# Reordering the per-slot pipeline: first-norm, transpose, scan, output and routing pieces across the vector, tensor, scalar and pool engines

A Trainium2 kernel in raw Bass, reviewed for correctness before it was run.

## The reference

~~~python
import numpy as np
import jax
import jax.numpy as jnp
def _softmax(x, axis=-1):
    return jax.nn.softmax(x, axis=axis)
def _gelu(x):
    return jax.nn.gelu(x, approximate=True)
def _silu(x):
    return jax.nn.silu(x)
def _sigmoid(x):
    return jax.nn.sigmoid(x)
def _layernorm(x, axis=-1, eps=1e-05):
    m = jnp.mean(x, axis=axis, keepdims=True)
    v = jnp.var(x, axis=axis, keepdims=True)
    return (x - m) / jnp.sqrt(v + eps)
def _scatter_add(tgt, idx, src, axis=0):
    return tgt.at[idx].add(src)
def _segment_sum(src, seg, n):
    return jax.ops.segment_sum(src, seg, n)
kernel_name = 'mk_adaln_d1_jaxref_r4_ecb777'
def setup_inputs(seed: int=0):
    np.random.seed(seed)
    _w = jnp.asarray
    def _L0_attn_setup():
        import jax, jax.numpy as jnp
        import numpy as np
        D = 256
        INNER = 384
        S = 16
        K = 3
        BATCH = 4
        L = 1024
        key = jax.random.key(seed)
        ks = jax.random.split(key, 8)
        x = jax.random.normal(ks[0], (BATCH, L, D), jnp.float32)
        ln_w = jnp.ones((D,), jnp.float32)
        ln_b = jnp.zeros((D,), jnp.float32)
        W_in = (jax.random.normal(ks[1], (D, 2 * INNER), jnp.float32) / np.sqrt(D)).astype(jnp.float32)
        conv_w = (jax.random.normal(ks[2], (INNER, K), jnp.float32) * 0.3).astype(jnp.float32)
        A = (-0.5 * jnp.eye(S) + 0.02 * jax.random.normal(ks[3], (S, S), jnp.float32)).astype(jnp.float32)
        Bm = (jax.random.normal(ks[4], (S, INNER), jnp.float32) / np.sqrt(INNER)).astype(jnp.float32)
        Cm = (jax.random.normal(ks[5], (INNER, S), jnp.float32) / np.sqrt(INNER)).astype(jnp.float32)
        W_out = (jax.random.normal(ks[6], (INNER, D), jnp.float32) / np.sqrt(INNER)).astype(jnp.float32)
        return dict(x=x, ln_w=ln_w, ln_b=ln_b, W_in=W_in, conv_w=conv_w, A=A, Bm=Bm, Cm=Cm, W_out=W_out)
    _L0_attn_in = _L0_attn_setup()
    def _L0_ffn_setup():
        import jax, jax.numpy as jnp
        import numpy as np
        B, T, C, H, E, MIN_E = (4, 512, 256, 128, 16, 2)
        IS_CAUSAL = False
        def _forward(hidden_states, sim_matrix, gates, q_proj, k_proj, v_proj, o_proj):
            b, t, c = hidden_states.shape
            n = b * t
            x = hidden_states.reshape(n, c)
            xn = x / jnp.maximum(jnp.linalg.norm(x, axis=-1, keepdims=True), 1e-12)
            sn = sim_matrix / jnp.maximum(jnp.linalg.norm(sim_matrix, axis=0, keepdims=True), 1e-12)
            logits = xn @ sn - jax.nn.sigmoid(gates)
            gated = jax.nn.relu(logits)
            hard = (gated > 0).astype(gated.dtype)
            mask = gated + jax.lax.stop_gradient(hard - gated)
            inactive = jnp.sum(hard, axis=1) == 0
            _, fb_idx = jax.lax.top_k(logits, MIN_E)
            fb = jnp.zeros((n, logits.shape[1]), gated.dtype).at[jnp.arange(n)[:, None], fb_idx].set(1.0)
            put = jax.lax.stop_gradient(inactive[:, None].astype(gated.dtype) * fb)
            mask = mask * (1.0 - put) + put
            masked = jnp.where(mask > 0, gated, -jnp.inf)
            w = jax.nn.softmax(masked, axis=-1)
            def moe_proj(p):
                y = jnp.einsum('nc,ech->neh', x, p)
                return jnp.einsum('ne,neh->nh', w, y)
            q = moe_proj(q_proj).reshape(b, t, -1)
            k = moe_proj(k_proj).reshape(b, t, -1)
            v = moe_proj(v_proj).reshape(b, t, -1)
            h = q.shape[-1]
            scores = jnp.einsum('bth,bsh->bts', q, k) / jnp.sqrt(jnp.asarray(h, q.dtype))
            if IS_CAUSAL and t > 1:
                causal = jnp.tril(jnp.ones((t, t), bool))
                scores = jnp.where(causal[None], scores, -jnp.inf)
            attn = jax.nn.softmax(scores, axis=-1)
            o = jnp.einsum('bts,bsh->bth', attn, v).reshape(n, h)
            z = jnp.einsum('ne,nh->enh', w, o)
            out = jnp.einsum('enh,ehc->nc', z, o_proj)
            return out.reshape(b, t, c)
        key = jax.random.key(seed)
        ks = jax.random.split(key, 6)
        lim_qkv = float(np.sqrt(6.0 / (C + H)))
        inp = {'hidden_states': jax.random.normal(ks[0], (B, T, C), jnp.float32), 'sim_matrix': jax.random.normal(ks[1], (C, E), jnp.float32), 'gates': jnp.zeros((E,), jnp.float32), 'q_proj': jax.random.uniform(ks[2], (E, C, H), jnp.float32, -lim_qkv, lim_qkv), 'k_proj': jax.random.uniform(ks[3], (E, C, H), jnp.float32, -lim_qkv, lim_qkv), 'v_proj': jax.random.uniform(ks[4], (E, C, H), jnp.float32, -lim_qkv, lim_qkv), 'o_proj': jax.random.uniform(ks[5], (E, H, C), jnp.float32, -lim_qkv, lim_qkv)}
        return inp
    _L0_ffn_in = _L0_ffn_setup()
    _L0_c = _w((lambda *s: np.random.randn(*s).astype(np.float32) * 0.05)(1, 256))
    _L0_wmod = _w((lambda *s: np.random.randn(*s).astype(np.float32) * 0.05)(256, 6 * 256) * 256 ** (-0.5))
    _d = {'L0_attn_x': _L0_attn_in['x'], 'L0_attn_ln_w': _L0_attn_in['ln_w'], 'L0_attn_ln_b': _L0_attn_in['ln_b'], 'L0_attn_W_in': _L0_attn_in['W_in'], 'L0_attn_conv_w': _L0_attn_in['conv_w'], 'L0_attn_A': _L0_attn_in['A'], 'L0_attn_Bm': _L0_attn_in['Bm'], 'L0_attn_Cm': _L0_attn_in['Cm'], 'L0_attn_W_out': _L0_attn_in['W_out'], 'L0_ffn_sim_matrix': _L0_ffn_in['sim_matrix'], 'L0_ffn_gates': _L0_ffn_in['gates'], 'L0_ffn_q_proj': _L0_ffn_in['q_proj'], 'L0_ffn_k_proj': _L0_ffn_in['k_proj'], 'L0_ffn_v_proj': _L0_ffn_in['v_proj'], 'L0_ffn_o_proj': _L0_ffn_in['o_proj'], 'L0_c': _L0_c, 'L0_wmod': _L0_wmod}
    _x0 = _d['L0_attn_x']
    _d['L0_attn_x'] = jax.random.normal(jax.random.fold_in(jax.random.key(seed), 1), (1, 4096, 256), dtype=_x0.dtype)
    del _x0
    return _d
def reference(L0_attn_x, L0_attn_ln_w, L0_attn_ln_b, L0_attn_W_in, L0_attn_conv_w, L0_attn_A, L0_attn_Bm, L0_attn_Cm, L0_attn_W_out, L0_ffn_sim_matrix, L0_ffn_gates, L0_ffn_q_proj, L0_ffn_k_proj, L0_ffn_v_proj, L0_ffn_o_proj, L0_c, L0_wmod):
    def _L0_attn_ref(x, ln_w, ln_b, W_in, conv_w, A, Bm, Cm, W_out):
        import jax, jax.numpy as jnp
        import numpy as np
        D = 256
        INNER = 384
        S = 16
        K = 3
        BATCH = 4
        L = 1024
        seq = x.shape[1]
        mu = x.mean(-1, keepdims=True)
        var = ((x - mu) ** 2).mean(-1, keepdims=True)
        h = (x - mu) * jax.lax.rsqrt(var + 1e-05) * ln_w + ln_b
        proj = h @ W_in
        data, gate = (proj[..., :INNER], proj[..., INNER:])
        xp = jnp.pad(data, ((0, 0), (K - 1, 0), (0, 0)))
        conv = sum((xp[:, j:j + seq, :] * conv_w[:, j] for j in range(K)))
        u = jax.nn.silu(conv)
        M = jnp.eye(S, dtype=x.dtype) + A.T
        Bu = jnp.einsum('bti,si->tbs', u, Bm)
        def step(state, bu_t):
            s = state @ M + bu_t
            return (s, s)
        init = jnp.zeros((x.shape[0], S), x.dtype)
        _, states = jax.lax.scan(step, init, Bu)
        y = jnp.einsum('tbs,is->bti', states, Cm)
        out = jax.nn.sigmoid(gate) * y @ W_out
        return x + out
    def _L0_ffn_ref(hidden_states, sim_matrix, gates, q_proj, k_proj, v_proj, o_proj):
        import jax, jax.numpy as jnp
        import numpy as np
        B, T, C, H, E, MIN_E = (4, 512, 256, 128, 16, 2)
        IS_CAUSAL = False
        def _forward(hidden_states, sim_matrix, gates, q_proj, k_proj, v_proj, o_proj):
            b, t, c = hidden_states.shape
            n = b * t
            x = hidden_states.reshape(n, c)
            xn = x / jnp.maximum(jnp.linalg.norm(x, axis=-1, keepdims=True), 1e-12)
            sn = sim_matrix / jnp.maximum(jnp.linalg.norm(sim_matrix, axis=0, keepdims=True), 1e-12)
            logits = xn @ sn - jax.nn.sigmoid(gates)
            gated = jax.nn.relu(logits)
            hard = (gated > 0).astype(gated.dtype)
            mask = gated + jax.lax.stop_gradient(hard - gated)
            inactive = jnp.sum(hard, axis=1) == 0
            _, fb_idx = jax.lax.top_k(logits, MIN_E)
            fb = jnp.zeros((n, logits.shape[1]), gated.dtype).at[jnp.arange(n)[:, None], fb_idx].set(1.0)
            put = jax.lax.stop_gradient(inactive[:, None].astype(gated.dtype) * fb)
            mask = mask * (1.0 - put) + put
            masked = jnp.where(mask > 0, gated, -jnp.inf)
            w = jax.nn.softmax(masked, axis=-1)
            def moe_proj(p):
                y = jnp.einsum('nc,ech->neh', x, p)
                return jnp.einsum('ne,neh->nh', w, y)
            q = moe_proj(q_proj).reshape(b, t, -1)
            k = moe_proj(k_proj).reshape(b, t, -1)
            v = moe_proj(v_proj).reshape(b, t, -1)
            h = q.shape[-1]
            scores = jnp.einsum('bth,bsh->bts', q, k) / jnp.sqrt(jnp.asarray(h, q.dtype))
            if IS_CAUSAL and t > 1:
                causal = jnp.tril(jnp.ones((t, t), bool))
                scores = jnp.where(causal[None], scores, -jnp.inf)
            attn = jax.nn.softmax(scores, axis=-1)
            o = jnp.einsum('bts,bsh->bth', attn, v).reshape(n, h)
            z = jnp.einsum('ne,nh->enh', w, o)
            out = jnp.einsum('enh,ehc->nc', z, o_proj)
            return out.reshape(b, t, c)
        return _forward(hidden_states, sim_matrix, gates, q_proj, k_proj, v_proj, o_proj)
    x = L0_attn_x
    mod = (_silu(L0_c) @ L0_wmod).reshape(L0_c.shape[0], 6, 1, -1)
    sa, ca, ga, sb, cb, gb = (mod[:, 0], mod[:, 1], mod[:, 2], mod[:, 3], mod[:, 4], mod[:, 5])
    ga = (2 * (ga >= 0) - 1) * jnp.maximum(jnp.abs(ga), 0.25)
    gb = (2 * (gb >= 0) - 1) * jnp.maximum(jnp.abs(gb), 0.25)
    h = _layernorm(x, axis=-1) * (1 + ca) + sa
    x = x + ga * _L0_attn_ref(h, L0_attn_ln_w, L0_attn_ln_b, L0_attn_W_in, L0_attn_conv_w, L0_attn_A, L0_attn_Bm, L0_attn_Cm, L0_attn_W_out)
    h = _layernorm(x, axis=-1) * (1 + cb) + sb
    x = x + gb * _L0_ffn_ref(h, L0_ffn_sim_matrix, L0_ffn_gates, L0_ffn_q_proj, L0_ffn_k_proj, L0_ffn_v_proj, L0_ffn_o_proj)
    return x
_drawn_inputs = setup_inputs
def setup_inputs(seed=0):
    import zlib
    import numpy as np
    out = dict(_drawn_inputs(seed))
    spreads = {'L0_attn_ln_w': (1.0, 0.6), 'L0_attn_ln_b': (0.0, 0.8), 'L0_ffn_gates': (0.0, 0.8)}
    factors = {'L0_attn_W_in': 5.616,
     'L0_attn_conv_w': 5.661,
     'L0_attn_Bm': 4.931,
     'L0_attn_Cm': 4.936,
     'L0_attn_W_out': 4.845,
     'L0_ffn_sim_matrix': 8.0,
     'L0_ffn_q_proj': 8.0,
     'L0_ffn_k_proj': 8.0,
     'L0_ffn_v_proj': 8.0,
     'L0_ffn_o_proj': 8.0}
    for name, (base, spread) in spreads.items():
        noise = np.random.default_rng([zlib.crc32(name.encode()), seed]).standard_normal(out[name].shape)
        drawn = base * np.exp(spread * noise) if base else spread * noise
        out[name] = jnp.asarray(drawn.astype(out[name].dtype))
    for name, factor in factors.items():
        out[name] = (out[name] * factor).astype(out[name].dtype)
    return out
~~~

## The kernel before

This version passed the check below.

Parts that the change does not touch are left out, as marked.

~~~python
from contextlib import ExitStack
import concourse.bass as bass
from concourse import mybir
F32 = mybir.dt.float32
F32R = mybir.dt.float32r
ALU = mybir.AluOpType
ACT = mybir.ActivationFunctionType
AX_X = mybir.AxisListType.X
def adaln_block_kernel(nc, x, ln_w, ln_b, w_in, conv_w, a_mat, a_mat_t, bm_t, cm_t, w_out,
                       sim, gates, q_proj, k_proj, v_proj, o_proj, cond, wmod, out):
    P = 128
    N, C = x.shape
    KC = C // P
    INNER = w_in.shape[1] // 2
    FI = INNER // P
    S = a_mat.shape[0]
    TAPS = conv_w.shape[1]
    E, _, H = q_proj.shape
    BT = 512
    TT = BT // P
    NB = N // BT
    NT = N // P
    KG = N // BT
    H3 = 3 * H
    SCALE = float(H) ** -0.5
    assert NB * S == P and NB % 2 == 0 and NB >= 4 and FI == 3 and KC == 2 and TT == 4 and E == 16
    assert H == P
    GT = BT * S // P
    SCAN = BT.bit_length() - 1
    X2_COLS = TT * C
    x2_dram = nc.dram_tensor("x2_scratch", (N, C), F32).ap()
    qk_dram = nc.dram_tensor("qk_scratch", (P, 2, N), F32).ap()
    v_dram = nc.dram_tensor("v_scratch", (N, H), F32).ap()
    bu_dram = nc.dram_tensor("bu_scratch", (NB, P, GT), F32).ap()
    st_dram = nc.dram_tensor("state_scratch", (2, NB, P, GT), F32).ap()
# ... lines 36 to 64 left out
    with ExitStack() as whole:
        def alloc(stack):
            def sb(name, shape, dt=F32):
                return stack.enter_context(nc.sbuf_tensor(name, shape, dt))
            return sb
        def sem(name):
            return whole.enter_context(nc.semaphore(name))
# ... lines 72 to 79 left out
        ps = whole.enter_context(nc.psum_tensor("ps", [P, 8, 512], F32))
# ... lines 81 to 104 left out
        h2 = carve([TT, C])
        x2 = carve([TT, C])
        gy = carve([FI, BT])
        h2t = carve([KC, BT])
# ... lines 109 to 119 left out
        WIN_COLS, XT_COLS = KC * 2 * INNER, KC * BT
# ... lines 121 to 134 left out
        pad = 4 * S
        powers = sb("powers", [P, SCAN, pad + P])
        wrap = sb("wrap", [P, P])
        minus_half = sb("minus_half", [P, TT])
# ... lines 139 to 159 left out
        scan_s = [sb("scan_a", [P, GT]), sb("scan_b", [P, GT])]
        carry = sb("carry", [P, 1])
        s_parts = sb("s_parts", [P, 2, GT], F32R)
        st_parts = sb("st_parts", [3 * S, BT], F32R)
# ... lines 164 to 196 left out
        mod_ready = sem("mod_ready")
        parts_ready = sem("parts_ready")
        colnorm_mm = sem("colnorm_mm")
        col_ss = sem("col_ss")
# ... lines 201 to 207 left out
        n2_transposed = sem("n2_transposed")
        ht_ready = sem("ht_ready")
        ht_lo_ready = sem("ht_lo_ready")
        proj_mm = sem("proj_mm")
# ... lines 212 to 233 left out
        out_mm = sem("out_mm")
        x2_ready = sem("x2_ready")
        h2_ready = sem("h2_ready")
        pool_b = sem("pool_b")
# ... lines 238 to 249 left out
        moe_mm = sem("moe_mm")
        moe_acc = sem("moe_acc")
        qk_mm = sem("qk_mm")
        qk_ready = sem("qk_ready")
        qk_out = [sem("qk_out0"), sem("qk_out1")]
        v_out = [sem("v_out0"), sem("v_out1")]
        kv_in = [sem(f"kv_in{g}") for g in range(NB)]
        q_in = sem("q_in")
        q_hi_ready = sem("q_hi_ready")
        k_hi_ready = sem("k_hi_ready")
        max_mm = sem("max_mm")
        max_red = sem("max_red")
        h_scaled = sem("h_scaled")
        win_free = sem("win_free")
        STEPS = TT * E
        MOE_BANKS, QK_BANK = 4, 7
        X0, X1, X2 = 4, 5, 6
        DVE_A, DVE_B, POOL_A, POOL_B = 5, 25, 2, 2
        N_PARAMS = 13
        MAX_FROM, MAX_EARLY = 6, TT * (KG - 1)
        PE_SCAN, PE_TRANSPOSE_N2, PE_Y, PE_OUT, PE_PROJECT = 1, 12, 16, 20, 22
        PE_TRANSPOSE_H2, PE_LOGITS, PE_BU = 36, 40, 46
        DVE_PIECES = {
            0: ("norm", 0), 1: ("carry", 0), 2: ("scan", 0), 3: ("norm", 1), 4: ("norm", 2), 5: ("norm", 3),
            6: ("norm", 4), 10: ("norm", 5),
            18: ("gate", 0), 21: ("x2", 0), 22: ("x2", 1), 23: ("x2", 2), 24: ("x2", 3), 26: ("conv", 0),
            27: ("x2", 4), 28: ("x2", 5), 30: ("x2", 6), 32: ("conv", 1), 34: ("conv", 2),
        }
        def tiles(i, p, t=0, n=1):
            return bass.ds(i * (2 * TT) + p * TT + t, n)
        def apart(eng):
            eng.sem_inc(carriers, 1)
        def pw_m(k, shift=0):
            return powers[:, k, pad - S * shift:pad - S * shift + P]
        with nc.Block() as block:
            @block.sync
            def _(sp):
                xv = tok_view(x)
                sp.dma_start(xt, xv[:, 0:TT, :]).then_inc(x_in, 16)
                cm_rows = [(cm_ld[n * S:(n + 1) * S, :], cm_t) for n in range(3)]
                params = [
                    (c_col[:], cond),
                    (wmod_ld, wmod.rearrange("(k p) n -> p k n", p=P)),
                    (lnw[:], ln_w),
                    (lnb[:], ln_b),
                    (win, w_in.rearrange("(k p) n -> p k n", p=P)),
                    (simt, sim.rearrange("(k p) e -> p k e", p=P)),
# ... lines 297 to 331 left out
                def x2_store(i, p):
                    sp.wait_ge(x2_ready, upto(i, p, 1, 1))
                    sp.dma_start(tok_view(x2_dram)[:, tiles(i, p, 0, TT), :], x2).then_inc(x2_out, 16)
                def x_load(i, p):
                    sp.wait_ge(r_ready, upto(i, p, 1, 0))
# ... lines 337 to 385 left out
            def _(pool):
# ... lines 387 to 401 left out
                def inv_std(i, p, n):
# ... lines 403 to 405 left out
                    nc.gpsimd.tensor_tensor(rs[:, n], var_eps[:, n], minus_half[:], ALU.pow).then_inc(rs_ready, 1)
                def first_norms(i, p):
                    link_a.block(i, p)
                    inv_std(i, p, 0)
                    inv_std(i, p, 1)
                def low_hidden(i, p):
                    pool.wait_ge(ht_ready, upto(i, p, 1, 1))
                    nc.gpsimd.tensor_tensor(xt_lo[1 - p], ht, xt_hi[1 - p].bitcast(F32), ALU.subtract
                                            ).then_inc(ht_lo_ready, 1)
# ... lines 415 to 420 left out
                def residual(i, p):
                    pool.wait_ge(n2_ready, upto(i, p, 1, 1))
                    ga = modv[:, 2:3, :].to_broadcast([P, TT, C])
                    nc.gpsimd.tensor_tensor(hb, hb, ga, ALU.mult).then_inc(h_scaled, 1)
                    wait(pool, x2_out, upto(i, p, 16, 0))
                    wait(pool, h2_ready, upto(i, p, 1, 0))
                    pool.wait_ge(h_scaled, upto(i, p, 1, 1))
                    nc.gpsimd.tensor_tensor(x2, xt, hb, ALU.add).then_inc(r_ready, 1)
                def conv_out(i, p):
                    pool.wait_ge(csig_ready, upto(i, p, 1, 1))
                    nc.gpsimd.tensor_tensor(sg, sg, cv, ALU.mult).then_inc(u_ready, 1)
                def row_norms(i, p):
                    pool.wait_ge(sumsq_ready, upto(i, p, 1, 1))
                    wait(pool, w_ready, upto(i, p, 1, 0))
                    apart(pool)
                    link_b.done(nc.gpsimd.tensor_scalar(sumsq[:], sumsq[:], 1e-24, None, ALU.max))
                    link_b.wait()
                    nc.gpsimd.tensor_tensor(inv_norm[:], sumsq[:], minus_half[:], ALU.pow
                                            ).then_inc(inv_norm_ready, 1)
                    pool.wait_ge(h2t_ready, upto(i, p, 1, 1))
                    nc.gpsimd.tensor_tensor(xt_lo[p], h2t, xt_hi[p].bitcast(F32), ALU.subtract
                                            ).then_inc(xlo_ready, 1)
                def first_half(i, p):
                    first_norms(i, p)
                    low_hidden(i, p)
                first_half(0, 0)
                pool.wait_ge(win_free, 1)
                residual(0, 0)
                conv_out(0, 0)
                def pieces(ahead, c, a):
                    if ahead >= 2:
                        first_half(*a)
                    second_norm(*c)
                    row_norms(*c)
                    if ahead >= 2:
                        conv_out(*a)
                        residual(*a)
                pieces(2, (0, 0), (0, 1))
                def slot(i, p, ahead):
                    if ahead:
                        pieces(ahead, following(i, p), (i + 1, p))
                slots(pool, slot)
            @block.scalar
            def _(act):
                act.wait_ge(params_in, 16 * N_PARAMS)
                nc.scalar.activation(c_sig[:], c_col[:], ACT.Sigmoid).then_inc(sig_ready, 1)
                nc.scalar.activation(sig_gates[:], sig_gates[:], ACT.Sigmoid).then_inc(sig_ready, 1)
                nc.scalar.copy(win_hi, win).then_inc(win_hi_ready, 1)
                nc.scalar.copy(cm_parts[:], cm_ld).then_inc(cm_hi_ready, 1)
                act.wait_ge(pool_const, 1)
                nc.scalar.copy(ones_r[:], ones_f[0:1, :])
                def split_w(e0, e1):
                    for e in range(e0, e1):
                        act.wait_ge(w_in_sem[e % 2], 16 * 3 * (e // 2 + 1))
                        nc.scalar.copy(w_hi[:, :, e], wst[:, e % 2]).then_inc(w_hi_ready, 1)
                def hidden(i, p):
                    act.wait_ge(n2_transposed, upto(i, p, 1, 1))
                    wait(act, moe_mm, upto(i, p, STEPS, -2 * STEPS))
                    for k in range(KC):
                        nc.scalar.activation(ht[:, k], ps[:, X1 + k, :], ACT.Identity,
                                             bias=lnb[:, k:k + 1], scale=lnw[:, k:k + 1])
                        ins = nc.scalar.activation(xt_hi[1 - p][:, k], ps[:, X1 + k, :], ACT.Identity,
                                                   bias=lnb[:, k:k + 1], scale=lnw[:, k:k + 1])
                    ins.then_inc(ht_ready, 1)
                def project_out(i, p, first=False):
                    wait(act, conv_ready, upto(i, p, 1, 0))
# ... lines 487 to 522 left out
                def x_parts(i, p):
# ... lines 524 to 527 left out
                    wait(act, moe_mm, upto(i, p, STEPS, -STEPS))
                    if not (isinstance(i, int) and 2 * i + p == NB - 1):
                        act.wait_ge(proj_mm, upto(i, p, 2 * FI, 4 * FI))
                    nc.scalar.copy(xt_hi[p], src).then_inc(h2t_ready, 1)
                def exp(i, p):
                    act.wait_ge(shifted_ready, upto(i, p, 1, 1))
                    nc.scalar.activation(shifted[:], shifted[:], ACT.Exp).then_inc(exp_ready, 1)
                def evacuate(i, p, t):
                    act.wait_ge(qk_mm, upto(i, p, TT, t + 1))
                    wait(act, qk_out[t % 2], upto(i, p, 16 * TT // 2, 16 * (t // 2)))
                    nc.scalar.copy(qk_st[:, t % 2], ps[:, QK_BANK, 0:2 * P].rearrange("p (a n) -> p a n", a=2)
                                   ).then_inc(qk_ready, 1)
                    act.wait_ge(qk_ready, upto(i, p, TT, t + 1))
                    cols = bass.ds(i * (2 * BT) + p * BT + t * P, P)
                    act.dma_start(qk_dram[:, :, cols], qk_st[:, t % 2]).then_inc(qk_out[t % 2], 16)
                    act.dma_start(v_dram[cols, :], acc[:, t % 2, 2 * H:]).then_inc(v_out[t % 2], 16)
                act.wait_ge(pool_const, 2)
                split_w(0, 1)
                hidden(0, 0)
                project_out(0, 0, first=True)
                conv_sigmoid(0, 0)
                split_w(1, 4)
                bu_store(0, 0)
                def pieces(ahead, c, a, tile):
                    if ahead >= 2:
                        hidden(*a)
                    tile(0)
                    if ahead >= 2:
                        project_out(*a)
                    row_squares(*c)
                    tile(1)
                    x_parts(*c)
                    if ahead >= 2:
                        conv_sigmoid(*a)
                        bu_store(*a)
                    exp(*c)
                    tile(2)
                    tile(3)
                pieces(2, (0, 0), (0, 1), lambda t: split_w(4 + 3 * t, 7 + 3 * t))
                def slot(i, p, ahead):
                    if ahead:
                        pieces(ahead, following(i, p), (i + 1, p), lambda t: evacuate(i, p, t))
                    else:
                        act.wait_ge(q_in, 16)
                        act.wait_ge(moe_mm, (NB - 1) * STEPS)
                        nc.scalar.copy(q_hi[:, 0], q_st[:, 0]).then_inc(q_hi_ready, 1)
                        for t in range(TT):
                            for g in (2 * t, 2 * t + 1):
# ... lines 576 to 585 left out
            def _(dve):
# ... lines 587 to 627 left out
                nc.vector.tensor_tensor(cm_parts[third, :], cm_ld[third, :], cm_parts[third, :].bitcast(F32),
                                        ALU.subtract).then_inc(parts_ready, 1)
                dve.wait_ge(mod_ready, 1)
                link, more = Link(dve, dve_a, DVE_A), Link(dve, dve_b, DVE_B)
# ... lines 632 to 693 left out
                def carry_in(i, p):
                    dve.wait_ge(scan_in, upto(i, p, 16, 16))
                    dve.wait_ge(carry_mm, upto(i, p, 1, 0))
                    tt(scan_s[0][0:S, 0:1], scan_s[0][0:S, 0:1], ps[0:S, X0, P:P + 1], ALU.add
                       ).then_inc(carry_added, 1)
                def scan_step(k, i, p):
                    if k == 0 and isinstance(i, int) and i == 0 and p == 0:
                        dve.wait_ge(scan_in, 16)
                    dve.wait_ge(scan_mm, upto(i, p, SCAN, k + 1))
                    tt(scan_s[(k + 1) % 2][:], scan_s[k % 2][:], ps[:, X0, (k % 2) * GT:(k % 2 + 1) * GT], ALU.add
                       ).then_inc(scan_add, 1)
                def state_parts(i, p):
                    dve.wait_ge(scan_add, upto(i, p, SCAN, SCAN))
                    wait(dve, st_out, upto(i, p, 32, 0))
                    nc.vector.tensor_copy(s_parts[:, 0], scan_s[SCAN % 2][:]).then_inc(s_hi_ready, 1)
                    dve.wait_ge(s_hi_ready, upto(i, p, 1, 1))
                    tt(s_parts[:, 1], scan_s[SCAN % 2][:], s_parts[:, 0].bitcast(F32), ALU.subtract
                       ).then_inc(s_parts_ready, 1)
                def gate_times_y(i, p):
# ... lines 713 to 718 left out
                def x2_piece(n, i, p):
# ... lines 720 to 725 left out
                    elif n == 1:
                        dve.wait_ge(r_ready, upto(i, p, 1, 1))
                        more.wait()
                        tt(x2, x2, h2, ALU.add).then_inc(x2_ready, 1)
                    elif n == 2:
                        dve.wait_ge(x2_ready, upto(i, p, 1, 1))
                        for t in range(TT):
                            ins = nc.vector.bn_stats(bst[:, 2, t], x2[:, t])
                        op(ins)
                    elif n == 3:
# ... lines 736 to 740 left out
                    elif n == 4:
                        dve.wait_ge(rs2_ready, upto(i, p, 1, 1))
                        op(normalize(h2, x2, 2))
                    elif n == 5:
                        more.wait()
# ... lines 746 to 749 left out
                def wide(a):
                    return a.to_broadcast([P, TT, E])
                def route_piece(n, i, p):
                    link = more
                    if n == 0:
# ... lines 755 to 813 left out
                    else:
                        link.wait()
                        nc.vector.tensor_copy(w_all[:, tiles(i, p, 0, TT), :], w_cur[:, p]).then_inc(w_ready, 1)
                X2_PIECES, ROUTE_PIECES = 7, 11
                def piece(n, kind, c, a, ahead):
                    if kind == "norm" and ahead >= 2:
                        norm_piece(n, *a)
                    elif kind == "conv" and ahead >= 2:
                        conv_piece(n, *a)
                    elif kind == "carry":
                        carry_in(*c)
                    elif kind == "gate":
                        gate_times_y(*c)
                    elif kind == "x2":
                        x2_piece(n, *c)
                    elif kind == "route":
                        route_piece(n, *c)
                def max_piece(n):
                    g, t = divmod(n, TT)
# ... lines 833 to 839 left out
                ins.then_inc(sn_ready, 1)
                for k in range(1, SCAN):
                    dve.wait_ge(pow_mm, k)
                    nc.vector.tensor_copy(powers[:, k, pad:], ps[:, QK_BANK, 0:P])
# ... lines 844 to 849 left out
                norm_piece(1, 0, 1)
                for k in range(SCAN):
                    scan_step(k, 0, 0)
                state_parts(0, 0)
                for n in range(2, 6):
# ... lines 855 to 864 left out
                split_w(7, 10)
                for n in range(ROUTE_PIECES):
                    route_piece(n, 0, 0)
                split_w(10, E)
                def slot(i, p, ahead):
                    c, a = following(i, p), (i + 1, p)
                    dve.wait_ge(w_ready, upto(i, p, 1, 1))
                    for s in range(STEPS):
                        t, e = divmod(s, E)
                        dve.wait_ge(moe_mm, upto(i, p, STEPS, s + 1))
                        src, w, dst = ps[:, s % MOE_BANKS, 0:H3], w_cur[:, p, t, e:e + 1], acc[:, t % 2]
                        if e == 0:
                            wait(dve, qk_mm, upto(i, p, TT, t - 1))
                            wait(dve, v_out[t % 2], upto(i, p, 16 * TT // 2, 16 * (t // 2)))
                            ts(dst, src, w, None, ALU.mult).then_inc(moe_acc, 1)
                        else:
                            dve.wait_ge(moe_acc, upto(i, p, STEPS, s))
                            nc.vector.scalar_tensor_tensor(out=dst, in0=src, scalar=w, in1=dst,
                                                           op0=ALU.mult, op1=ALU.add).then_inc(moe_acc, 1)
                        if ahead:
                            if s in DVE_PIECES:
                                kind, n = DVE_PIECES[s]
                                piece(n, kind, c, a, ahead)
                            if PE_SCAN + 1 <= s < PE_SCAN + 1 + SCAN:
                                scan_step(s - PE_SCAN - 1, *c)
                            if s == PE_SCAN + 1 + SCAN:
                                state_parts(*c)
                            if s >= PE_LOGITS + 4 and s - PE_LOGITS - 4 < ROUTE_PIECES:
                                route_piece(s - PE_LOGITS - 4, *c)
                        elif s >= MAX_FROM and (s - MAX_FROM) % 2 == 1 and (s - MAX_FROM) // 2 < MAX_EARLY:
                            max_piece((s - MAX_FROM) // 2)
                slots(dve, slot)
            @block.tensor
            def _(pe):
                pe.wait_ge(pre_dve, 3)
                for b in range(3):
                    for k in range(KC):
                        ins = nc.tensor.matmul(ps[:, X0 + b, :], c_bc[:, k, :], wmod_ld[:, k, b * BT:(b + 1) * BT],
                                               start=(k == 0), stop=(k == KC - 1))
                ins.then_inc(mod_mm, 1)
                pe.wait_ge(pool_const, 2)
                for k in range(KC):
                    ins = nc.tensor.matmul(ps[:, QK_BANK, 0:E], ones_f[:], sim_sq[:, k, :],
                                           start=(k == 0), stop=(k == KC - 1))
                ins.then_inc(colnorm_mm, 1)
                def n2_transposes(i, p):
                    pe.wait_ge(n2_ready, upto(i, p, 1, 1))
                    for k in range(KC):
                        for t in range(TT):
                            ins = nc.tensor.transpose(ps[:, X1 + k, t * P:(t + 1) * P],
                                                      n2[:, t, k * P:(k + 1) * P], ident[:])
                    ins.then_inc(n2_transposed, 1)
                def project(f, i, p):
                    if f == 0:
                        pe.wait_ge(ht_lo_ready, upto(i, p, 1, 1))
                        wait(pe, x2_ready, upto(i, p, 1, 0))
                    wait(pe, proj_evac, upto(i, p, 2 * FI, f - 2))
                    cols = slice(f * P, (f + 1) * P)
                    for k in range(KC):
                        for n, (a, b) in enumerate(((win_hi, xt_hi), (win_hi, xt_lo), (win_lo, xt_hi))):
                            ins = nc.tensor.matmul(ps[:, X0 + (f + 2) % 3, :], a[:, k, cols], b[1 - p][:, k, :],
                                                   start=(k == 0 and n == 0), stop=(k == KC - 1 and n == 2))
                    ins.then_inc(proj_mm, 1)
                def input_term(i, p):
                    pe.wait_ge(u_ready, upto(i, p, 1, 1))
                    pe.wait_ge(proj_evac, upto(i, p, 2 * FI, 2 * FI))
                    wait(pe, h2t_ready, upto(i, p, 1, 0))
                    for f in range(FI):
                        ins = nc.tensor.matmul(ps[0:S, X1, :], bmt[:, f, :], sg[:, f, :],
                                               start=(f == 0), stop=(f == FI - 1))
                    ins.then_inc(bu_mm, 1)
                def carry_piece(i, p):
                    pe.wait_ge(w_ready, upto(i, p, 1, 0))
                    pe.wait_ge(s_parts_ready, upto(i, p, 1, 0))
                    nc.tensor.matmul(ps[0:S, X0, P:P + 1], powers[:, 0, pad + P - S:pad + P],
                                     scan_s[SCAN % 2][:, GT - 1:GT], start=True, stop=True).then_inc(carry_mm, 1)
                def scan_piece(k, i, p, first=False):
                    d = 1 << k
                    if k:
                        pe.wait_ge(scan_add, upto(i, p, SCAN, k))
                    elif first:
                        pe.wait_ge(scan_in, 16)
                    else:
                        pe.wait_ge(carry_added, upto(i, p, 1, 0))
                    src, dst = scan_s[k % 2], ps[:, X0, (k % 2) * GT:(k % 2 + 1) * GT]
                    if d < GT:
                        nc.tensor.matmul(dst[:, d:GT], pw_m(k), src[:, 0:GT - d], start=True, stop=True)
                        ins = nc.tensor.matmul(dst[:, 0:d], pw_m(k, 1), src[:, GT - d:GT], start=True, stop=True)
                    else:
                        ins = nc.tensor.matmul(dst, pw_m(k, d // GT), src[:], start=True, stop=True)
                    ins.then_inc(scan_mm, 1)
                def y_piece(i, p, ahead):
                    pe.wait_ge(st_in, upto(i, p, 48, 48))
                    pe.wait_ge(bu_ready, upto(i, p, 1, 1))
                    if ahead >= 2:
                        pe.wait_ge(ht_ready, upto(i, p, 1, 2))
                    for f in range(FI):
                        ins = nc.tensor.matmul(ps[:, X0 + f, :], cm_parts[:, f * P:(f + 1) * P], st_parts[:],
                                               start=True, stop=True)
                    ins.then_inc(y_mm, 1)
                def out_piece(i, p):
                    pe.wait_ge(gy_ready, upto(i, p, 1, 1))
                    for t in range(TT):
                        dst = ps[:, X0 + t // 2, (t % 2) * C:(t % 2 + 1) * C]
                        for f in range(FI):
                            ins = nc.tensor.matmul(dst, gy[:, f, t * P:(t + 1) * P], wout[:, f, :],
                                                   start=(f == 0), stop=(f == FI - 1))
                    ins.then_inc(out_mm, 1)
                def h2_transposes(i, p):
                    pe.wait_ge(h2_ready, upto(i, p, 1, 1))
                    if not (isinstance(i, int) and 2 * i + p == NB - 1):
                        pe.wait_ge(proj_evac, upto(i, p, 2 * FI, 4 * FI))
                    for k in range(KC):
                        for t in range(TT):
                            ins = nc.tensor.transpose(ps[:, X1 + k, t * P:(t + 1) * P],
                                                      h2[:, t, k * P:(k + 1) * P], ident[:])
# ... lines 981 to 998 left out
                    if n >= 2:
                        pe.wait_ge(max_red, n - 1)
                    nc.tensor.matmul(ps[:, X0 + n % 2, :], q_hi[:, 0, t * P:(t + 1) * P], k_hi[:, g * BT:(g + 1) * BT],
                                     start=True, stop=True).then_inc(max_mm, 1)
                pe.wait_ge(mod_ready, 1)
                n2_transposes(0, 0)
                pe.wait_ge(win_free, 1)
                for f in range(2 * FI):
                    project(f, 0, 0)
                pe.wait_ge(col_ss, 1)
                for k in range(1, SCAN):
                    pe.wait_ge(pow_ready, k)
                    m, mt = powers[:, k - 1, pad:], powers_t[:, (k - 1) % 2]
                    nc.tensor.matmul(ps[:, QK_BANK, 0:P], mt, m, start=True, stop=True)
                    nc.tensor.matmul(ps[:, QK_BANK, P:2 * P], m, mt, start=True, stop=True).then_inc(pow_mm, 1)
                input_term(0, 0)
                pe.wait_ge(pow_ready, SCAN)
                for k in range(SCAN):
                    scan_piece(k, 0, 0, first=True)
                pe.wait_ge(bu_ready, 1)
                n2_transposes(0, 1)
                pe.wait_ge(parts_ready, 1)
                y_piece(0, 0, 2)
                out_piece(0, 0)
                for f in range(2 * FI):
                    project(f, 0, 1)
                h2_transposes(0, 0)
                pe.wait_ge(sn_ready, 1)
                logits_piece(0, 0)
                input_term(0, 1)
                pe.wait_ge(w_lo_ready, E)
                def slot(i, p, ahead):
                    c, a = following(i, p), (i + 1, p)
                    pe.wait_ge(xlo_ready, upto(i, p, 1, 1))
                    for s in range(STEPS):
                        t, e = divmod(s, E)
                        wait(pe, moe_acc, upto(i, p, STEPS, s - MOE_BANKS + 1))
                        rows = slice(t * P, (t + 1) * P)
                        for k in range(KC):
                            for n, (x_part, w_part) in enumerate(((xt_hi, w_hi), (xt_hi, w_lo), (xt_lo, w_hi))):
                                ins = nc.tensor.matmul(
                                    ps[:, s % MOE_BANKS, 0:H3], x_part[p][:, k, rows],
                                    w_part[:, k, e].rearrange("p t h -> p (t h)"),
                                    start=(k == 0 and n == 0), stop=(k == KC - 1 and n == 2))
                        ins.then_inc(moe_mm, 1)
                        if e == 2 and t:
                            qk_transposes(i, p, t - 1)
                        if ahead:
                            if s == PE_SCAN - 1:
                                carry_piece(*c)
                            if PE_SCAN <= s < PE_SCAN + SCAN:
                                scan_piece(s - PE_SCAN, *c)
                            if s == PE_Y:
                                y_piece(*c, ahead)
                            if s == PE_OUT:
                                out_piece(*c)
                            if s == PE_TRANSPOSE_H2:
                                h2_transposes(*c)
                            if s == PE_LOGITS:
                                logits_piece(*c)
                        if ahead >= 2:
                            if s == PE_TRANSPOSE_N2:
                                n2_transposes(*a)
                            if PE_PROJECT <= s < PE_PROJECT + 2 * FI:
                                project(s - PE_PROJECT, *a)
                            if s == PE_BU:
                                input_term(*a)
                        if not ahead and s >= MAX_FROM and (s - MAX_FROM) % 2 == 0 and (s - MAX_FROM) // 2 < MAX_EARLY:
                            max_piece((s - MAX_FROM) // 2)
                    qk_transposes(i, p, TT - 1)
                slots(pe, slot)
        one.close()
        three = whole.enter_context(ExitStack())
        sb = alloc(three)
# ... lines 1073 to 1078 left out
        PB = 3
# ... lines 1080 to 1118 left out
        S_BANK, MAX_BANK, O_BANK, Y_BANK, NEG_BANK = 0, 2, 3, 5, 7
        O_FROM = 2 * NB
        LAG = 2
        PAIRS = E // 2
        assert TT * PAIRS == NT and TT * KG == NT
        def before(i, p):
            return (i - 1, 1) if p == 0 else (i, 0)
# ... lines 1126 to 1135 left out
        with nc.Block() as block:
# ... lines 1137 to 1155 left out
            def _(pool):
# ... lines 1157 to 1164 left out
                def body(i, p, first, last):
                    for j in range(NT):
# ... lines 1167 to 1171 left out
                        else:
                            pool.wait_ge(p_summed, upto(i, p, NT, j))
                            nc.gpsimd.tensor_tensor(p_sum[:, p], p_sum[:, p], pf[:, j % PB], ALU.add
                                                    ).then_inc(p_summed, 1)
                        if not first and j % PAIRS == LAG + 1 and j >= PAIRS:
                            finish_tile(*before(i, p), j // PAIRS - 1)
                    if not first:
# ... lines 1179 to 1184 left out
            def _(act):
# ... lines 1186 to 1205 left out
                def body(i, p, first, last):
                    more = not last and not (isinstance(i, int) and i == NB // 2 - 1)
                    for j in range(NT):
                        if more and j == PB:
                            load_q(i + 1, p)
                        if first and j % 2 == 1 and j // 2 < NB - 2:
                            split_v(j // 2 + 2)
                        if first and j == O_FROM:
                            act.wait_ge(o_in, 16)
                        if first and O_FROM <= j < O_FROM + E // 2:
                            pair = slice(2 * (j - O_FROM), 2 * (j - O_FROM) + 2)
                            nc.scalar.copy(o_hi[:, pair], o_stage[:, pair]).then_inc(o_hi_ready, 1)
# ... lines 1218 to 1235 left out
            def _(dve):
# ... lines 1237 to 1292 left out
                def body(i, p, first, last):
                    for j in range(NT + LAG):
                        if first and j // 2 < NB - 1:
                            (low_v if j % 2 else low_k)(j // 2 + 1)
                        if first and O_FROM < j <= O_FROM + E // 2:
                            low_o(j - O_FROM - 1)
                        if 1 <= j <= NT:
                            low_part(i, p, j - 1)
                        if not last and j < NT:
                            max_piece(*following(i, p), j)
                        if not first and j >= LAG:
                            accumulate(*before(i, p), j - LAG)
                    if not last:
# ... lines 1306 to 1314 left out
                    dve.wait_ge(w_out_ready, upto(i, p, 1, 1))
                    if not last and not (isinstance(i, int) and i == NB // 2 - 1):
                        split_q(i + 1, p)
                def finish():
# ... lines 1319 to 1322 left out
            def _(pe):
# ... lines 1324 to 1373 left out
                def body(i, p, first, last):
                    for j in range(NT + LAG):
                        if first and j % TT == 0 and j < NT:
                            pe.wait_ge(k_lo_ready, j // TT + 1)
                        if first and j % TT == LAG:
                            pe.wait_ge(v_lo_ready, j // TT + 1)
                        if j < NT:
                            scores(i, p, j)
                        if not last and j < NT:
                            max_piece(*following(i, p), j)
                        if not first and j >= LAG:
                            project(*before(i, p), j - LAG)
                        if j >= LAG:
# ... lines 1387 to 1401 left out
def kernel(**inputs):
# ... lines 1403 to 1418 left out
    for name, value in laid.items():
        arrays["in_" + name] = np.ascontiguousarray(value)
        args.append(nc.dram_tensor("in_" + name, value.shape, mybir.dt.from_np(value.dtype), kind="ExternalInput").ap())
    out = nc.dram_tensor("out_x", (n, c), F32, kind="ExternalOutput").ap()
# ... lines 1423 to 1426 left out
~~~

## The change

Each slot overlaps the MoE steps of one block with the state scan of the next block `c` and the first half of the block after that, `a`. The change runs the scan of `c` first, then its y and output products. Only afterwards does it transpose and project `a`, so y no longer waits for the hidden activations of `a`. The waits move with the work: `x2_ready` now guards the n2 transposes and the `ht_ready` wait in `y_piece` goes away. The scalar and pool queues are reordered to match, and routing starts two steps earlier.

~~~diff
--- before.py
+++ after.py
@@ -266,15 +266,14 @@
         X0, X1, X2 = 4, 5, 6
         DVE_A, DVE_B, POOL_A, POOL_B = 5, 25, 2, 2
         N_PARAMS = 13
         MAX_FROM, MAX_EARLY = 6, TT * (KG - 1)
-        PE_SCAN, PE_TRANSPOSE_N2, PE_Y, PE_OUT, PE_PROJECT = 1, 12, 16, 20, 22
-        PE_TRANSPOSE_H2, PE_LOGITS, PE_BU = 36, 40, 46
+        PE_SCAN, PE_Y, PE_OUT, PE_TRANSPOSE_N2, PE_PROJECT = 1, 16, 19, 22, 27
+        PE_TRANSPOSE_H2, PE_LOGITS, PE_BU, DVE_ROUTE = 35, 40, 45, 42
         DVE_PIECES = {
-            0: ("norm", 0), 1: ("carry", 0), 2: ("scan", 0), 3: ("norm", 1), 4: ("norm", 2), 5: ("norm", 3),
-            6: ("norm", 4), 10: ("norm", 5),
-            18: ("gate", 0), 21: ("x2", 0), 22: ("x2", 1), 23: ("x2", 2), 24: ("x2", 3), 26: ("conv", 0),
-            27: ("x2", 4), 28: ("x2", 5), 30: ("x2", 6), 32: ("conv", 1), 34: ("conv", 2),
+            0: ("carry", 0), 11: ("norm", 0), 13: ("norm", 1), 14: ("norm", 2), 15: ("norm", 3), 16: ("norm", 4),
+            17: ("gate", 0), 18: ("norm", 5), 20: ("x2", 0), 21: ("x2", 1), 22: ("x2", 2), 23: ("x2", 3),
+            26: ("x2", 4), 27: ("x2", 5), 29: ("x2", 6), 31: ("conv", 0), 33: ("conv", 1), 35: ("conv", 2),
         }
         def tiles(i, p, t=0, n=1):
             return bass.ds(i * (2 * TT) + p * TT + t, n)
         def apart(eng):
@@ -439,19 +438,19 @@
                                             ).then_inc(inv_norm_ready, 1)
                     pool.wait_ge(h2t_ready, upto(i, p, 1, 1))
                     nc.gpsimd.tensor_tensor(xt_lo[p], h2t, xt_hi[p].bitcast(F32), ALU.subtract
                                             ).then_inc(xlo_ready, 1)
-                def first_half(i, p):
-                    first_norms(i, p)
-                    low_hidden(i, p)
-                first_half(0, 0)
+                first_norms(0, 0)
+                low_hidden(0, 0)
                 pool.wait_ge(win_free, 1)
                 residual(0, 0)
                 conv_out(0, 0)
                 def pieces(ahead, c, a):
                     if ahead >= 2:
-                        first_half(*a)
+                        first_norms(*a)
                     second_norm(*c)
+                    if ahead >= 2:
+                        low_hidden(*a)
                     row_norms(*c)
                     if ahead >= 2:
                         conv_out(*a)
                         residual(*a)
@@ -548,12 +547,11 @@
                 conv_sigmoid(0, 0)
                 split_w(1, 4)
                 bu_store(0, 0)
                 def pieces(ahead, c, a, tile):
+                    tile(0)
                     if ahead >= 2:
                         hidden(*a)
-                    tile(0)
-                    if ahead >= 2:
                         project_out(*a)
                     row_squares(*c)
                     tile(1)
                     x_parts(*c)
@@ -884,14 +882,14 @@
                         if ahead:
                             if s in DVE_PIECES:
                                 kind, n = DVE_PIECES[s]
                                 piece(n, kind, c, a, ahead)
-                            if PE_SCAN + 1 <= s < PE_SCAN + 1 + SCAN:
-                                scan_step(s - PE_SCAN - 1, *c)
-                            if s == PE_SCAN + 1 + SCAN:
+                            if PE_SCAN <= s < PE_SCAN + SCAN:
+                                scan_step(s - PE_SCAN, *c)
+                            if s == PE_SCAN + SCAN - 1:
                                 state_parts(*c)
-                            if s >= PE_LOGITS + 4 and s - PE_LOGITS - 4 < ROUTE_PIECES:
-                                route_piece(s - PE_LOGITS - 4, *c)
+                            if s >= DVE_ROUTE and s - DVE_ROUTE < ROUTE_PIECES:
+                                route_piece(s - DVE_ROUTE, *c)
                         elif s >= MAX_FROM and (s - MAX_FROM) % 2 == 1 and (s - MAX_FROM) // 2 < MAX_EARLY:
                             max_piece((s - MAX_FROM) // 2)
                 slots(dve, slot)
             @block.tensor
@@ -908,17 +906,17 @@
                                            start=(k == 0), stop=(k == KC - 1))
                 ins.then_inc(colnorm_mm, 1)
                 def n2_transposes(i, p):
                     pe.wait_ge(n2_ready, upto(i, p, 1, 1))
+                    wait(pe, x2_ready, upto(i, p, 1, 0))
                     for k in range(KC):
                         for t in range(TT):
                             ins = nc.tensor.transpose(ps[:, X1 + k, t * P:(t + 1) * P],
                                                       n2[:, t, k * P:(k + 1) * P], ident[:])
                     ins.then_inc(n2_transposed, 1)
                 def project(f, i, p):
                     if f == 0:
                         pe.wait_ge(ht_lo_ready, upto(i, p, 1, 1))
-                        wait(pe, x2_ready, upto(i, p, 1, 0))
                     wait(pe, proj_evac, upto(i, p, 2 * FI, f - 2))
                     cols = slice(f * P, (f + 1) * P)
                     for k in range(KC):
                         for n, (a, b) in enumerate(((win_hi, xt_hi), (win_hi, xt_lo), (win_lo, xt_hi))):
@@ -952,13 +950,11 @@
                         ins = nc.tensor.matmul(dst[:, 0:d], pw_m(k, 1), src[:, GT - d:GT], start=True, stop=True)
                     else:
                         ins = nc.tensor.matmul(dst, pw_m(k, d // GT), src[:], start=True, stop=True)
                     ins.then_inc(scan_mm, 1)
-                def y_piece(i, p, ahead):
+                def y_piece(i, p):
                     pe.wait_ge(st_in, upto(i, p, 48, 48))
                     pe.wait_ge(bu_ready, upto(i, p, 1, 1))
-                    if ahead >= 2:
-                        pe.wait_ge(ht_ready, upto(i, p, 1, 2))
                     for f in range(FI):
                         ins = nc.tensor.matmul(ps[:, X0 + f, :], cm_parts[:, f * P:(f + 1) * P], st_parts[:],
                                                start=True, stop=True)
                     ins.then_inc(y_mm, 1)
@@ -1015,12 +1011,12 @@
                 pe.wait_ge(pow_ready, SCAN)
                 for k in range(SCAN):
                     scan_piece(k, 0, 0, first=True)
                 pe.wait_ge(bu_ready, 1)
+                pe.wait_ge(parts_ready, 1)
+                y_piece(0, 0)
+                out_piece(0, 0)
                 n2_transposes(0, 1)
-                pe.wait_ge(parts_ready, 1)
-                y_piece(0, 0, 2)
-                out_piece(0, 0)
                 for f in range(2 * FI):
                     project(f, 0, 1)
                 h2_transposes(0, 0)
                 pe.wait_ge(sn_ready, 1)
@@ -1048,9 +1044,9 @@
                                 carry_piece(*c)
                             if PE_SCAN <= s < PE_SCAN + SCAN:
                                 scan_piece(s - PE_SCAN, *c)
                             if s == PE_Y:
-                                y_piece(*c, ahead)
+                                y_piece(*c)
                             if s == PE_OUT:
                                 out_piece(*c)
                             if s == PE_TRANSPOSE_H2:
                                 h2_transposes(*c)
~~~

## The check

The check is the build for the chip, then a run in the instruction-level simulator with its race detector on. The run must end, and the outputs must be finite and agree with the reference within bounds. The ways it can end:

A. it passes
B. a data race: two accesses to the same memory (SBUF, PSUM or DRAM) that nothing orders, a PSUM bank conflict among them
C. a semaphore race: a wait that different increments can meet, or an increment or clear that is not ordered with a wait and can change what the wait sees
D. deadlock or hang: instructions wait on each other for ever, whether the build finds the cycle, the simulator stops, or the run times out
E. NaN or inf turns up in an output or on the way
F. wrong values: finite, but they differ from the reference by more than the check allows
G. a read of memory that was never written or still holds another tile's data, or an access out of bounds
H. the build refuses the kernel: no space, an operand or instruction that the hardware rules do not allow, or a check of the builder such as low-precision accumulation
I. the chip stops the program with an error

## The review, before the run

Write m for the slot's block, so `c` is m+1 and `a` is m+2. Omitted lines are taken to behave as in the version that passed.

**PSUM banks X0..X2 (4, 5, 6), the main risk.**
- `y_piece` overwrites all three.
  - X1 last held Bu of `c`, covered by `pe.wait_ge(bu_ready, upto(i, p, 1, 1))`.
  - X2 last held the h2 transposes of block m. `input_term` waited for `h2t_ready` in the previous slot.
  - X0 held the scan sums. `st_in` follows `state_parts`, which waits for all nine `scan_add`.
  - The dropped `ht_ready` wait protected n2 transposes that now come later.
- `out_piece` writes X0 and X1 after `gy_ready`, so y has been read.
- `n2_transposes(a)` writes X1 and X2. `wait(pe, x2_ready, upto(i, p, 1, 0))` asks for m+2, reached when `x2` of `c` is added. The omitted `x2_piece` 0 must read the output product, and `more.wait()` precedes that addition.
- `project` starts at X2 after `ht_lo_ready`, which follows `hidden`. It takes X0 at f=1, already freed by the earlier `x2_ready` wait in PE order.
- `h2_transposes` at 35 still waits for every `proj_evac` of `a`.

**Deadlock between PE and DVE.** PE at step s needs `moe_acc` through s-4. DVE at s needs the MoE product of s, which PE issues before its pieces.
- Scan: PE piece k and DVE `scan_step(k)` both sit at s=k+1. PE waits for the previous add, DVE for this product. Carry is at 0 on both. `state_parts` follows `scan_step(8)` at s=9 and waits for `scan_add`.
- y at 16, gate at 17, out at 19, x2 0/1 at 20/21, n2 transposes at 22. Norm 5 is at 18, so both waits at 22 can be met.
- Project at 27 needs `low_hidden`, now behind `second_norm(c)`. That needs x2 3 at DVE step 23, which PE cannot block from 27.
- x2 4 at 26 needs the pool's second norm, which no longer sits behind `low_hidden`.
- Conv starts at 31, against projections at 27 to 32. PE can run four steps ahead of DVE.
- Routing starts at 42, after logits at 40. Its `exp` follows `bu_store(a)`, which needs PE step 45. That step needs only the accumulation of step 41.

**Scalar queue.** `tile(0)` waits for the q/k transposes at 18, then `hidden` for 22. `tile(1)` waits for 34, `x_parts` for 35. DVE's `v_out` waits at 32 and 48 come after tiles 0 and 1 were issued.

**Prologue, the place of least trust**, because DVE and SP lines are omitted. `split_w(4, 7)` now precedes `hidden(0, 1)`.
- A cycle would need a weight load or low split up to expert 6 to depend on `hidden(0, 1)`.
- The old order put this split before `project_out(0, 1)`, so nothing feeding it could depend on the projections.
- The remaining old paths from `hidden`, through y and through second norm behind `low_hidden`, have been removed.
- The new wait of `n2_transposes(0, 1)` on `x2_ready` ≥ 1 needs y, gate, out and the residual of (0,0). Putting the split first also prevents a loop through `hidden`.

**SBUF reuse.**
- `xt_hi[1-p]`: `hidden` still waits for MoE through m-1. `x_parts(c)` still waits for `proj_mm` of `a`.
- `xt_lo[1-p]`: `low_hidden(a)` remains before `row_norms(c)`, and `h2t_ready` implies the projections have finished reading.
- `ht`: its old reader, `low_hidden(c)`, precedes `project(c)` and so the new transposes.
- `hb` and `xt`: the x load follows `r_ready`, before the first norm.
- The gate data is replaced only after projections that follow `x2_ready`, hence after gate-times-y.
- Residual doubt: n2 now stays live while `gy` and `h2` are written. An alias in the omitted carving would break that, but nothing shown suggests one.

**Counts and tail.** Norm 0–5, x2 0–6, conv 0–2, gate and carry each appear once; the removed "scan" entry had no handler. All nine scan steps and eleven route pieces fit within 64 steps. With `ahead == 1`, only work for `c` runs. For block zero the new wait asks for 0, as `project` did before. Arithmetic, shapes and dtypes are unchanged.

Chances: A 0.85, B 0.05, C 0.01, D 0.05, E 0.005, F 0.02, G 0.005, H 0.005, I 0.005.

Forecast: A.

## The result

The version passed the check.

## Which parts matter

Each of these was run through the same check:

- the change without its part at lines 912 to 912 (from `for k in range(KC):`) of the kernel before: failed with a data race ("PsumBankConflict: PSUM bank conflict (core 0): DVE READ(ps) and the earlier PE WRITE(ps) both use PSUM bank 5, partitions 0-31, and nothing orders them: the earlier instruction is PE instruction #105 and engine DVE is only synchronized with PE instructions through #101. Two engines may not access one 2048-byte PSUM bank within the same 32-partition quadrant at the same time, reads included and whether or not their bytes overlap (here partitions 0-127 on PE and 0-127 on DVE): the bank is one single-ported RAM per partition and the hardware does not arbitr")

## Why

The riskiest place is PSUM bank 5, which is `X1`. `out_piece` writes its product into X0 and X1, DVE must read it out, and `n2_transposes` writes X1 and X2.

In the old order the n2 transposes came before `y_piece`. The first PE write to banks X0 to X2 after the output product was then `project`, so the guard sat there at `f == 0`. The change makes `n2_transposes` the first writer of these banks, and the guard moves with it: `wait(pe, x2_ready, upto(i, p, 1, 0))`. `x2_ready` is incremented by `tt(x2, x2, h2, ALU.add)` after `more.wait()`, which comes after the earlier x2 piece.

The run with a part left out decides this. Without the added line, and with the old wait in `project` still deleted, the check failed with `PsumBankConflict`: DVE READ against an earlier PE WRITE on bank 5, with DVE synchronized only "through #101".

The PE prologue counts out to match, counting only matmuls and transposes, from 1:
- 6 for the modulation, 2 for the column norms and 8 for the first transposes;
- 36 for the projections, 16 for the powers and 3 for the input term;
- 15 for the scan (six pieces of two, three of one), 3 for y and 12 for the output.

The sum is 101, the last matmul of `out_piece(0, 0)`. Then #102 to #105 are the four transposes of `n2_transposes(0, 1)` into X1. On that count, the transposes overran the read of the output product. That read is in a line left out, so its identity is inferred from the synchronization with #101.

The `ht_ready` wait removed from `y_piece` protected n2 transposes that now come later. y still waits for `bu_ready` before reusing X1. Before that, `input_term` of the previous slot waited for `h2t_ready`, which frees X2. `st_in` comes after all the scan additions, which frees X0.

The step numbers also hold. PE at step s needs `moe_acc` through s-4, and DVE at step s needs that step's MoE product, which PE issues before its pieces. PE now stops at 22 for `n2_ready` and `x2_ready`. DVE reaches these at 18 (norm 5) and 21 (x2 1), so both can be met.

Had x2 1 or norm 5 been at 23, DVE would have waited in code order for the MoE product of step 23. PE issues that product only after its step-22 wait, so neither could move to 23 (not run).

The DVE scan step moved to the same step as its PE piece. This is safe because PE issues `scan_piece` after the step's MoE product and does not need that step's accumulation. Routing at 42 cannot block PE's input term at 45, which needs accumulations only through step 41.

In the scalar queue, `tile(0)` needs the q/k transposes at 18 and `hidden` needs the n2 transposes at 22, so the new queue order follows PE's.

No run isolates the pool order, the scalar order or the deletion from `y_piece`. The code settles the deletion: `ht_ready` for `a` comes from `hidden`, which waits for n2 transposes that PE now issues after y, so the old wait would have blocked PE for ever (not run). Whether the pool and scalar orders were needed is not settled. Whether n2 shares a buffer with `gy` or `h2` is decided in lines left out; the passing run reported no conflict there.

## On a chip

The PSUM page of the Trainium skill says that the hardware does not arbitrate two engines on one bank and quadrant: the run ends with an error status and colliding data can be wrong, so the `x2_ready` guard matters there as much as in the simulator. Nothing shown ran on a chip, so whether the new order is faster there, and how the results come out there, is open.

## The review in hindsight

The forecast was right. The deciding step was naming the new first writer after the output product and pairing it with its guard: "`n2_transposes(a)` writes X1 and X2. `wait(pe, x2_ready, upto(i, p, 1, 0))` asks for m+2, reached when `x2` of `c` is added." The run without that line failed on exactly this, at bank 5. Checking the two PE waits at step 22 against DVE steps 18 and 21 closed the deadlock that moving the wait could have caused.

The review called the prologue the place of least trust, but mainly for a possible cycle through `split_w`. By the instruction count, the failing run broke in the prologue too, yet on the PSUM bank: `n2_transposes(0, 1)` directly after `out_piece(0, 0)`. The review did note that wait there, and treated it as a possible deadlock rather than as the needed order.

## What to carry to other kernels

When pieces that share PSUM banks are reordered, find for each bank the first writer after every read, and check that the wait for that read stands in front of that writer. A guard left with the old first writer would come too late here: PE would pass the new writer before reaching it. The run without the moved wait had the guard in neither place, and it failed at the new first writer. Check the prologue as well as the steady loop, because the same helper runs there in a different neighbourhood. The Trainium skill's PSUM page gives bank and quadrant as the unit to guard, reads included.
